# A change to a kernel

A Trainium2 kernel in Tile for eight cores. Each change is traced through the code before it is run; then its result is given, and at the end why.

## The inputs

From the reference program:

~~~python
kernel_name = 'mk_flamingo_gated_d1_seqx_r2_7198af'
~~~

The reference program's inputs, by name, type and shape, before any split over the cores:

~~~text
x: bfloat16 [8, 512, 512]
ctx_1024: bfloat16 [8, 512, 512]
g_xattn: bfloat16 [1]
g_ffn: bfloat16 [1]
L0_xattn_Wq: bfloat16 [512, 512]
L0_xattn_bq: bfloat16 [512]
L0_xattn_Wk: bfloat16 [512, 512]
L0_xattn_bk: bfloat16 [512]
L0_xattn_Wv: bfloat16 [512, 512]
L0_xattn_bv: bfloat16 [512]
L0_xattn_Wo: bfloat16 [512, 512]
L0_xattn_bo: bfloat16 [512]
L0_xattn_w1: bfloat16 [64, 3]
L0_xattn_b1: bfloat16 [64]
L0_xattn_w2: bfloat16 [64, 64]
L0_xattn_b2: bfloat16 [64]
L0_xattn_w3: bfloat16 [1, 64]
L0_xattn_b3: bfloat16 [1]
L0_ffn_w1: bfloat16 [2048, 512]
L0_ffn_w2: bfloat16 [512, 2048]
~~~

## The kernel

This version passes the check below.

~~~python
import math
import concourse.bass as bass
import concourse.tile as tile
from concourse import mybir
from concourse.masks import make_identity
BF = mybir.dt.bfloat16
F32 = mybir.dt.float32
U16 = mybir.dt.uint16
ALU = mybir.AluOpType
ACTF = mybir.ActivationFunctionType
AX = mybir.AxisListType
MAGIC = 12582912.0
EPS = 1e-5
LOG_T_MIN = math.log(0.1)
LOG_T_MAX = math.log(10.0)
def input_shard_spec():
    ax = ("core_a", "core_b", "hbm")
    return {"x": (ax, None, None), "ctx_1024": (ax, None, None)}
def kernel(tc, ins, outs):
    nc = tc.nc
    out = outs[0]
    V, A, G, T = nc.vector, nc.scalar, nc.gpsimd, nc.tensor
    ET = mybir.EngineType
    with (
        tc.sbuf_pool(name="const", bufs=1) as cp,
        tc.sbuf_pool(name="work", bufs=2) as wp,
        tc.sbuf_pool(name="epool", bufs=5) as ep,
        tc.manual_schedule(engines={ET.PE, ET.Activation, ET.DVE}),
    ):
        pE = tc.sbuf_pool(name="early", bufs=1)
        pe = pE.__enter__()
        x_t = [cp.tile([128, 512], BF, name=f"x{t}") for t in range(4)]
        for t in range(4):
            nc.scalar.dma_start(out=x_t[t][:], in_=ins["x"][0, t * 128:(t + 1) * 128, :])
        bq_b = cp.tile([128, 4], BF, name="bq_b")
        bk_b = cp.tile([128, 4], BF, name="bk_b")
        nc.scalar.dma_start(out=bk_b[:], in_=ins["L0_xattn_bk"][:].rearrange("(t p) -> p t", p=128))
        nc.scalar.dma_start(out=bq_b[:], in_=ins["L0_xattn_bq"][:].rearrange("(t p) -> p t", p=128))
        def tload(name, src, cols, rows, pool=cp):
            t = pool.tile([128, cols // 128, rows], BF, name=name)
            nc.sync.dma_start_transpose(out=t[:], in_=src)
            return t
        ctxT = tload("ctxT", ins["ctx_1024"][0], 512, 512, pe)
        WkT = tload("WkT", ins["L0_xattn_Wk"][:, :], 512, 512, pe)
        WqT = tload("WqT", ins["L0_xattn_Wq"][:, :], 512, 512, pe)
        WvT = tload("WvT", ins["L0_xattn_Wv"][:, :], 512, 512, pe)
        w1T = tload("w1T", ins["L0_ffn_w1"][:, :], 512, 2048)
        w2T = tload("w2T", ins["L0_ffn_w2"][:, :], 2048, 512)
        WoT = tload("WoT", ins["L0_xattn_Wo"][:, :], 512, 512)
        bv_b = cp.tile([128, 512], BF, name="bv_b")
        bo_b = cp.tile([128, 512], BF, name="bo_b")
        mw1_b = cp.tile([128, 64, 3], BF, name="mw1_b")
        mw1r = cp.tile([64, 3], BF, name="mw1r")
        mw2_b = cp.tile([64, 64], BF, name="mw2_b")
        sv_b = cp.tile([64, 4], BF, name="sv_b")
        gs_b = cp.tile([128, 3], BF, name="gs_b")
        D = nc.sync
        D.dma_start(out=bv_b[:], in_=ins["L0_xattn_bv"][:].partition_broadcast(128))
        D.dma_start(out=mw2_b[:], in_=ins["L0_xattn_w2"][:, :])
        D.dma_start(out=mw1_b[:], in_=ins["L0_xattn_w1"][:, :].rearrange("a b -> (a b)").partition_broadcast(128).rearrange("p (a b) -> p a b", b=3))
        D.dma_start(out=mw1r[:], in_=ins["L0_xattn_w1"][:, :])
        D.dma_start(out=sv_b[:, 0:1], in_=ins["L0_xattn_b1"][:].rearrange("(p o) -> p o", o=1))
        D.dma_start(out=sv_b[:, 1:2], in_=ins["L0_xattn_b2"][:].rearrange("(p o) -> p o", o=1))
        D.dma_start(out=sv_b[:, 2:3], in_=ins["L0_xattn_w3"][:, :].rearrange("o p -> p o"))
        for i, n in enumerate(("g_xattn", "g_ffn", "L0_xattn_b3")):
            D.dma_start(out=gs_b[:, i:i + 1], in_=ins[n][:].partition_broadcast(128))
        D.dma_start(out=bo_b[:], in_=ins["L0_xattn_bo"][:].partition_broadcast(128))
        ident = cp.tile([128, 128], BF, name="ident")
        make_identity(nc, ident[:])
        mhalf = cp.tile([128, 4], F32, name="mhalf")
        V.memset(mhalf[:], -0.5)
        ones = cp.tile([128, 128], BF, name="ones")
        V.memset(ones[:], 1.0)
        onesf = cp.tile([128, 128], F32, name="onesf")
        V.memset(onesf[:], 1.0)
        zeros = cp.tile([128, 512], BF, name="zeros")
        V.memset(zeros[:], 0.0)
        mask4 = cp.tile([128, 4], F32, name="mask4")
        V.memset(mask4[:], 0.0)
        for j in range(4):
            V.memset(mask4[32 * j:32 * j + 32, j:j + 1], 1.0)
        lnc = cp.tile([128, 1], F32, name="lnc")
        V.memset(lnc[:], math.log(math.sqrt(32.0) / 2.0))
        QTa = cp.tile([128, 8, 512], BF, name="QTa")
        KTa = cp.tile([128, 8, 512], BF, name="KTa")
        Va = cp.tile([128, 4, 16, 33], BF, name="Va")
        rs32 = 1.0 / math.sqrt(32.0)
        bqs = cp.tile([128, 4], F32, name="bqs")
        bks = cp.tile([128, 4], F32, name="bks")
        def rstd_of(mv, n, name):
            r = wp.tile([128, n], F32, name=name)
            ve = wp.tile([128, n], F32, name=name + "e")
            V.tensor_scalar(ve[:], mv, EPS, None, ALU.add)
            G.tensor_tensor(r[:], ve[:], mhalf[:, 0:n], ALU.pow)
            return r
        st = cp.tile([128, 4, 6], F32, name="st")
        mv = cp.tile([128, 4, 2], F32, name="mv")
        for t in range(4):
            V.bn_stats(st[:, t, :], x_t[t][:])
        for t in range(4):
            V.bn_aggr(mv[:, t, :], st[:, t, :])
        r1 = rstd_of(mv[:, :, 1], 4, "r1")
        V.tensor_copy(bks[:], bk_b[:])
        V.tensor_scalar(bqs[:], bq_b[:], rs32, None, ALU.mult)
        xn = pe.tile([128, 4, 512], BF, name="xn")
        xnT = pe.tile([128, 4, 512], BF, name="xnT")
        for t in range(4):
            V.tensor_scalar(xn[:, t, :], x_t[t][:], mv[:, t, 0:1], r1[:, t:t + 1], ALU.subtract, ALU.mult)
        for b in range(2):
            G.memset(KTa[64 * b + 32:64 * b + 64, :, :], 1.0)
            G.memset(QTa[64 * b + 32:64 * b + 64, :, :], 0.0)
        G.memset(Va[:, :, :, 32:33], 1.0)
        QT = cp.tile([128, 4, 512], BF, name="QT")
        KT = cp.tile([128, 4, 512], BF, name="KT")
        SQ = cp.tile([128, 4], F32, name="SQ")
        SK = cp.tile([128, 4], F32, name="SK")
        negm = cp.tile([128, 4, 16], F32, name="negm")
        Z1 = cp.tile([128, 4, 16], F32, name="Z1")
        rZ1 = cp.tile([128, 4, 16], F32, name="rZ1")
        ent = cp.tile([128, 16], F32, name="ent")
        junk = cp.tile([128, 128], F32, name="junk")
        pA = tc.psum_pool(name="psA", bufs=1)
        psA = pA.__enter__()
        def mt(shape, dt, name):
            return psA.tile(shape, dt, name=name, tag="m")
        def proj(W, src, g, name):
            p = mt([128, 512], F32, name)
            for i in range(4):
                T.matmul(p[:], W[:, i, g * 128:(g + 1) * 128], src[:, i, :], start=i == 0, stop=i == 3)
            return p
        def kproj(g):
            p = proj(WkT, ctxT, g, "pk")
            A.activation(KT[:, g, :], p[:], ACTF.Identity, bias=bks[:, g:g + 1], accum_out=SK[:, g:g + 1])
        def qproj(g):
            p = proj(WqT, xnT, g, "pq")
            A.activation(QT[:, g, :], p[:], ACTF.Identity, bias=bqs[:, g:g + 1], scale=rs32, accum_out=SQ[:, g:g + 1])
        def xtr(t):
            pt = psA.tile([128, 4, 128], BF, name="pt", tag="S", bufs=3)
            for i in range(4):
                T.transpose(pt[:, i, :], xn[:, t, i * 128:(i + 1) * 128], ident[:])
            (V.tensor_copy if t % 2 else A.copy)(xnT[:, :, t * 128:(t + 1) * 128], pt[:])
        steps = [(g, qt, u) for g in range(4) for qt in range(4) for u in range(2)]
        St, Et, Pt, Gt = {}, {}, {}, {}
        def p1_S(s):
            g, qt, u = steps[s]
            S = psA.tile([128, 2, 512], F32, name="S", tag="S", bufs=3)
            for jj in range(2):
                j = 2 * u + jj
                T.matmul(S[:, jj, :], QT[32 * j:32 * j + 32, g, qt * 128:(qt + 1) * 128], KT[32 * j:32 * j + 32, g, :], start=True, stop=True)
            St[s] = S
        def p1_max(s):
            g, qt, u = steps[s]
            h0 = 4 * g + 2 * u
            V.tensor_reduce(negm[:, qt, h0:h0 + 2], St[s][:], AX.X, ALU.max, negate=True)
        def p1_exp(s):
            g, qt, u = steps[s]
            h0 = 4 * g + 2 * u
            E = ep.tile([128, 2, 512], BF, name="E", tag="E")
            for jj in range(2):
                A.activation(E[:, jj, :], St[s][:, jj, :], ACTF.Exp, bias=negm[:, qt, h0 + jj:h0 + jj + 1], accum_out=Z1[:, qt, h0 + jj:h0 + jj + 1])
            Et[s] = E
        def p1_P(s):
            g, qt, u = steps[s]
            h0 = 4 * g + 2 * u
            V.reciprocal(rZ1[:, qt, h0:h0 + 2], Z1[:, qt, h0:h0 + 2])
            P = ep.tile([128, 2, 512], BF, name="P")
            for jj in range(2):
                G.tensor_scalar(P[:, jj, :], Et[s][:, jj, :], rZ1[:, qt, h0 + jj:h0 + jj + 1], 0.0, ALU.mult, ALU.add)
            Pt[s] = P
        def p1_gram(s):
            g, qt, u = steps[s]
            if s % 8 == 0:
                Gt[g] = psA.tile([128, 4, 128], F32, name="Gp", tag="g")
                T.matmul(Gt[g][:].rearrange("p a b -> p (a b)"), zeros[:, 0:128], zeros[:], start=True, stop=False, skip_group_check=True)
            for jj in range(2):
                for c in range(4):
                    pc = Pt[s][:, jj, c * 128:(c + 1) * 128]
                    T.matmul(Gt[g][:, 2 * u + jj, :], pc, pc, start=False, stop=(qt == 3 and c == 3), skip_group_check=True)
        def p1_ent(g):
            for j in range(4):
                V.tensor_tensor_reduce(junk[:], Gt[g][:, j, :], ident[:], 1.0, 0.0, ALU.mult, ALU.add, ent[:, 4 * g + j:4 * g + j + 1])
        def vproj(t):
            pv = mt([128, 512], F32, "pv")
            for i in range(4):
                T.matmul(pv[:], ctxT[:, i, t * 128:(t + 1) * 128], WvT[:, i, :], start=i == 0, stop=i == 3)
            V.tensor_tensor(Va[:, t, :, 0:32], pv[:].rearrange("p (h d) -> p h d", d=32), bv_b[:].rearrange("p (h d) -> p h d", d=32), ALU.add)
        w1f = w1T[:].rearrange("p a b -> p (a b)")
        w2f = w2T[:].rearrange("p a b -> p (a b)")
        wsp = {}
        def wabs(n, b):
            wf = (w1f, w2f)[n]
            if (n, b) == (0, 0):
                wsp[0] = mt([128, 2], F32, "wsp")
            absw = wp.tile([128, 2048], BF, name="absw", tag="absw")
            V.tensor_scalar(absw[:].bitcast(U16), wf[:, b * 2048:(b + 1) * 2048].bitcast(U16), 0x7FFF, None, ALU.bitwise_and)
            for i in range(16):
                T.matmul(wsp[0][:, n:n + 1], absw[:, i * 128:(i + 1) * 128], ones[:, 0:1], start=b == 0 and i == 0, stop=b == 3 and i == 15)
        sw = cp.tile([128, 2], F32, name="sw")
        rsw = cp.tile([128, 2], F32, name="rsw")
        swp = cp.tile([128, 2], F32, name="swp")
        sg = cp.tile([128, 2], F32, name="sg")
        tg = cp.tile([128, 2], F32, name="tg")
        gs = cp.tile([128, 3], F32, name="gs")
        def wscale():
            V.tensor_copy(swp[:], wsp[0][:])
            sp = mt([128, 2], F32, "sp")
            T.matmul(sp[:], onesf[:], swp[:], start=True, stop=True)
            V.tensor_scalar(sw[:], sp[:], 1.0 / (2048.0 * 512.0), EPS, ALU.mult, ALU.max)
            V.reciprocal(rsw[:], sw[:])
            V.tensor_scalar(sg[:], sw[:], 1.0 / 127.0, None, ALU.mult)
            V.tensor_scalar(sg[:, 1:2], sg[:, 1:2], tg[:, 1:2], None, ALU.mult)
        def tern(n, c):
            wc = (w1f, w2f)[n][:, c * 2048:(c + 1) * 2048]
            V.tensor_scalar(wc, wc, rsw[:, n:n + 1], 192.0, ALU.mult, ALU.add)
            V.tensor_scalar(wc, wc, 193.0, 191.0, ALU.min, ALU.max)
            if n == 0:
                V.tensor_scalar(wc, wc, 192.0, None, ALU.subtract)
            else:
                G.tensor_scalar(wc, wc, -192.0, 1.0, ALU.add, ALU.mult)
        W1F = cp.tile([128, 3, 64], F32, name="W1F")
        sv = cp.tile([64, 4], F32, name="sv")
        b1p = cp.tile([64, 1], F32, name="b1p")
        w3b = cp.tile([64, 128], F32, name="w3b")
        mw2T = cp.tile([64, 64], F32, name="mw2T")
        def small_prep():
            for f, sc in enumerate((1.0 / (512.0 * 512.0), -1.0 / 512.0, 1.0 / (512.0 * 511.0))):
                V.tensor_scalar(W1F[:, f, :], mw1_b[:, :, f], sc, None, ALU.mult)
            V.tensor_copy(sv[:, 0:3], sv_b[:, 0:3])
            V.tensor_scalar(b1p[:], mw1r[:, 2:3], -1.0 / (512.0 * 511.0), None, ALU.mult)
            V.tensor_tensor(b1p[:], b1p[:], sv[:, 0:1], ALU.add)
            V.tensor_scalar(w3b[:], ones[0:64, :], sv[:, 2:3], None, ALU.mult)
            V.tensor_copy(gs[:], gs_b[:])
            A.activation(tg[:], gs[:, 0:2], ACTF.Tanh)
            w2p = mt([64, 64], BF, "w2p")
            T.transpose(w2p[:], mw2_b[:], ident[0:64, 0:64])
            V.tensor_copy(mw2T[:], w2p[:])
        xb = cp.tile([128, 4, 512], F32, name="xb")
        def xb_prep(t):
            G.tensor_scalar(xb[:, t, :], bo_b[:], tg[:, 0:1], 0.0, ALU.mult, ALU.add)
            G.tensor_tensor(xb[:, t, :], xb[:, t, :], x_t[t][:], ALU.add)
        prod = cp.tile([128, 4], F32, name="prod")
        rm = cp.tile([128, 4, 4], F32, name="rm")
        def mean_feat():
            V.tensor_tensor(prod[:], SQ[:], SK[:], ALU.mult)
            for g in range(4):
                V.tensor_scalar(rm[:, g, :], mask4[:], prod[:, g:g + 1], None, ALU.mult)
        kproj(0)
        kproj(1)
        for t in range(4):
            xtr(t)
        qproj(0)
        p1_S(0)
        p1_max(0)
        kproj(2)
        p1_S(1)
        kproj(3)
        extras = {2: lambda: qproj(1), 5: lambda: qproj(2), 8: lambda: qproj(3),
                  10: small_prep,
                  11: lambda: vproj(0), 12: lambda: vproj(1), 13: lambda: vproj(2), 14: lambda: vproj(3),
                  16: lambda: wabs(0, 0), 17: lambda: wabs(0, 1), 19: lambda: wabs(0, 2), 20: lambda: wabs(0, 3),
                  22: lambda: wabs(1, 0), 23: lambda: wabs(1, 1), 25: lambda: wabs(1, 2), 26: lambda: wabs(1, 3),
                  28: wscale, 29: mean_feat}
        for s in range(32):
            if s + 2 < 32:
                p1_S(s + 2)
            if s + 1 < 32:
                p1_max(s + 1)
            p1_exp(s)
            if s >= 1:
                p1_P(s - 1)
            if s >= 3:
                p1_gram(s - 3)
                if (s - 3) % 8 == 7:
                    p1_ent((s - 3) // 8)
            if s in extras:
                extras[s]()
            if s == 10:
                for j in range(4):
                    dst = slice(64 * (j % 2), 64 * (j % 2) + 32)
                    nc.sync.dma_start(out=KTa[dst, j // 2::2, :], in_=KT[32 * j:32 * j + 32, :, :])
                    nc.sync.dma_start(out=QTa[dst, j // 2::2, :], in_=QT[32 * j:32 * j + 32, :, :])
        nmb = cp.tile([128, 4, 2, 8], BF, name="nmb")
        V.tensor_copy(nmb[:].rearrange("p q b t -> p q t b"), negm[:].rearrange("p q (t b) -> p q t b", b=2))
        mp = mt([16, 512], F32, "mp")
        for qt in range(4):
            T.matmul(mp[:, qt * 128:(qt + 1) * 128], nmb[:, qt, :, :].rearrange("p b t -> p (b t)"), ident[:], start=True, stop=True)
        MT = cp.tile([16, 512], BF, name="MT")
        V.tensor_copy(MT[:], mp[:])
        for b in range(2):
            nc.sync.dma_start(out=QTa[64 * b + 32:64 * b + 33, :, :], in_=MT[8 * b:8 * b + 8, :])
        p1_P(31)
        p1_gram(29)
        h1p = mt([64, 16], F32, "h1p")
        T.matmul(h1p[:], W1F[:, 0, :], rm[:].rearrange("p a b -> p (a b)"), start=True, stop=False)
        for qt in range(4):
            T.matmul(h1p[:], W1F[:, 1, :], negm[:, qt, :], start=False, stop=False)
        p1_gram(30)
        tern(0, 0)
        p1_gram(31)
        p1_ent(3)
        T.matmul(h1p[:], W1F[:, 2, :], ent[:], start=False, stop=True)
        g1 = cp.tile([64, 16], F32, name="g1")
        A.activation(g1[:], h1p[:], ACTF.Gelu, bias=b1p[:])
        tern(0, 1)
        h2p = psA.tile([64, 16], F32, name="h2p", tag="g")
        T.matmul(h2p[:], mw2T[:], g1[:], start=True, stop=True)
        g2 = cp.tile([64, 16], F32, name="g2")
        A.activation(g2[:], h2p[:], ACTF.Gelu, bias=sv[:, 1:2])
        ltp = mt([128, 16], F32, "ltp")
        T.matmul(ltp[:], w3b[:], g2[:], start=True, stop=True)
        lt = cp.tile([128, 16], F32, name="lt")
        V.tensor_scalar(lt[:], ltp[:], gs[:, 2:3], LOG_T_MIN, ALU.add, ALU.max)
        V.tensor_scalar(lt[:], lt[:], LOG_T_MAX, None, ALU.min)
        ct = cp.tile([128, 8], F32, name="ct")
        for b in range(2):
            A.activation(ct[64 * b:64 * b + 64, :], lt[64 * b:64 * b + 64, b::2], ACTF.Exp, bias=lnc[64 * b:64 * b + 64, :], scale=-1.0)
        pA.__exit__(None, None, None)
        pE.__exit__(None, None, None)
        def qscale(t):
            qs = slice(t * 128, t * 128 + 128)
            for p in range(8):
                V.tensor_scalar(QTa[:, p, qs], QTa[:, p, qs], ct[:, p:p + 1], None, ALU.mult)
        pL = tc.sbuf_pool(name="late", bufs=1)
        every = pL.__enter__().tile([128, 4, 8, 512], BF, name="every")
        mine = [cp.tile([128, 512], BF, name=f"mine{t}") for t in range(4)]
        pB = tc.psum_pool(name="psB", bufs=2)
        psB = pB.__enter__()
        S2t, E2t, avt, attn_t, stt = {}, {}, {}, {}, {}
        def p2_S(i):
            t, p = divmod(i, 8)
            qs = slice(t * 128, t * 128 + 128)
            S2 = psB.tile([128, 2, 4, 128], F32, name="S2", tag="S2")
            for c in range(4):
                for b in range(2):
                    r = slice(64 * b, 64 * b + 64)
                    T.matmul(S2[:, b, c, :], KTa[r, p, c * 128:(c + 1) * 128], QTa[r, p, qs], start=True, stop=True)
            S2t[i] = S2
        def p2_exp(i):
            e = ep.tile([128, 2, 4, 128], BF, name="E2", tag="E")
            A.activation(e[:], S2t[i][:], ACTF.Exp)
            E2t[i] = e
        def p2_av(i):
            t, p = divmod(i, 8)
            if p == 0:
                attn_t[t] = wp.tile([128, 16, 32], BF, name="attn")
            if p % 4 == 0:
                avt[0] = psB.tile([128, 8, 33], F32, name="av", tag="av", bufs=2)
            av = avt[0]
            for b in range(2):
                h = 2 * p + b
                for c in range(4):
                    T.matmul(av[:, h % 8, :], E2t[i][:, b, c, :], Va[:, c, h, :], start=c == 0, stop=c == 3)
            if p % 4 == 3:
                half = p // 4
                rz = wp.tile([128, 8], F32, name="rz")
                V.reciprocal(rz[:], av[:, :, 32])
                V.tensor_tensor(attn_t[t][:, 8 * half:8 * half + 8, :], av[:, :, 0:32], rz[:].unsqueeze(2).to_broadcast([128, 8, 32]), ALU.mult)
        def pm(shape, dt, name):
            return psB.tile(shape, dt, name=name, tag="m")
        def tA(t):
            at = attn_t[t][:].rearrange("p h d -> p (h d)")
            pt = pm([128, 4, 128], BF, "pt1")
            for i in range(4):
                T.transpose(pt[:, i, :], at[:, i * 128:(i + 1) * 128], ident[:])
            aT = wp.tile([128, 4, 128], BF, name="aT")
            V.tensor_copy(aT[:], pt[:])
            po = pm([128, 512], F32, "po")
            for g in range(4):
                T.matmul(po[:], aT[:, g, :], WoT[:, g, :], start=g == 0, stop=g == 3)
            x1 = wp.tile([128, 512], F32, name="x1", bufs=3)
            V.scalar_tensor_tensor(x1[:], po[:], tg[:, 0:1], xb[:, t, :], ALU.mult, ALU.add)
            st2 = wp.tile([128, 6], F32, name="st2")
            mv2 = wp.tile([128, 2], F32, name="mv2")
            V.bn_stats(st2[:], x1[:])
            V.bn_aggr(mv2[:], st2[:])
            r2 = rstd_of(mv2[:, 1:2], 1, "r2")
            xc = wp.tile([128, 512], F32, name="xc")
            V.tensor_scalar(xc[:], x1[:], mv2[:, 0:1], None, ALU.subtract)
            am = wp.tile([128, 1], F32, name="am")
            V.tensor_reduce(am[:], xc[:], AX.X, ALU.max, apply_absolute_value=True)
            V.tensor_scalar(am[:], am[:], r2[:], EPS, ALU.mult, ALU.max)
            qs_ = wp.tile([128, 1], F32, name="qs_")
            V.reciprocal(qs_[:], am[:])
            V.tensor_scalar(qs_[:], qs_[:], r2[:], 127.0, ALU.mult, ALU.mult)
            xq = wp.tile([128, 512], BF, name="xq")
            V.tensor_scalar(xc[:], xc[:], qs_[:], MAGIC, ALU.mult, ALU.add)
            V.tensor_scalar(xq[:], xc[:], MAGIC, None, ALU.subtract)
            al = wp.tile([128, 1], F32, name="al")
            V.tensor_scalar(al[:], am[:], sg[:, 0:1], None, ALU.mult)
            stt[t] = dict(x1=x1, xq=xq, al=al)
        def tB0(t):
            d = stt[t]
            pt = pm([128, 4, 128], BF, "pt2")
            for i in range(4):
                T.transpose(pt[:, i, :], d["xq"][:, i * 128:(i + 1) * 128], ident[:])
            d["xqT"] = wp.tile([128, 4, 128], BF, name="xqT")
            V.tensor_copy(d["xqT"][:], pt[:])
            d["H"] = wp.tile([128, 2048], F32, name="H")
            d["hm4"] = wp.tile([128, 4], F32, name="hm4")
        def tB1(t, n):
            d = stt[t]
            ph = pm([128, 512], F32, "ph")
            for i in range(4):
                T.matmul(ph[:], d["xqT"][:, i, :], w1T[:, i, n * 512:(n + 1) * 512], start=i == 0, stop=i == 3)
            hn = d["H"][:, n * 512:(n + 1) * 512]
            A.activation(hn, ph[:], ACTF.Gelu, scale=d["al"][:])
            V.tensor_reduce(d["hm4"][:, n:n + 1], hn, AX.X, ALU.max, apply_absolute_value=True)
        def tC1(t):
            d = stt[t]
            hm = wp.tile([128, 1], F32, name="hm")
            V.tensor_reduce(hm[:], d["hm4"][:], AX.X, ALU.max)
            V.tensor_scalar(hm[:], hm[:], EPS, None, ALU.max)
            hs = wp.tile([128, 1], F32, name="hs")
            V.reciprocal(hs[:], hm[:])
            V.tensor_scalar(hs[:], hs[:], 127.0, None, ALU.mult)
            d["hq"] = wp.tile([128, 2048], BF, name="hq")
            for n in range(4):
                sl = slice(n * 512, (n + 1) * 512)
                V.tensor_scalar(d["H"][:, sl], d["H"][:, sl], hs[:], MAGIC, ALU.mult, ALU.add)
                if n % 2:
                    G.tensor_scalar(d["hq"][:, sl], d["H"][:, sl], -MAGIC, 1.0, ALU.add, ALU.mult)
                else:
                    V.tensor_scalar(d["hq"][:, sl], d["H"][:, sl], MAGIC, None, ALU.subtract)
            d["be"] = wp.tile([128, 1], F32, name="be")
            V.tensor_scalar(d["be"][:], hm[:], sg[:, 1:2], None, ALU.mult)
            d["hqT"] = wp.tile([128, 16, 128], BF, name="hqT")
        def tC2(t, n):
            d = stt[t]
            pt = pm([128, 4, 128], BF, "pt3")
            for i in range(4):
                T.transpose(pt[:, i, :], d["hq"][:, (4 * n + i) * 128:(4 * n + i + 1) * 128], ident[:])
            V.tensor_copy(d["hqT"][:, 4 * n:4 * n + 4, :], pt[:])
        def tC3(t):
            d = stt[t]
            py = pm([128, 512], F32, "py")
            for i in range(16):
                T.matmul(py[:], d["hqT"][:, i, :], w2T[:, i, :], start=i == 0, stop=i == 15)
            V.scalar_tensor_tensor(mine[t][:], py[:], d["be"][:], d["x1"][:], ALU.mult, ALU.add)
        qscale(0)
        for t in range(4):
            xb_prep(t)
        p2_S(0)
        p2_S(1)
        for c in range(2, 4):
            tern(0, c)
        for c in range(4):
            tern(1, c)
        for t in range(1, 4):
            qscale(t)
        with tc.collective(replica_groups=[list(range(8))], shared_outs=[every[:]], sems=4) as cc:
            def send(t):
                cc.remote_dma_broadcast_einops(every[:, t], mine[t][:], remote_sem=cc.sems[t], repeat="R p f -> S p R f")
                cc.wait_inc(cc.sems[t], 16, acquire=[every[:, t]])
                nc.sync.dma_start(out=out[:, t * 128:(t + 1) * 128, :].rearrange("r p f -> p r f"), in_=every[:, t])
            def extra(t, p):
                if p == 0 and t >= 1:
                    tA(t - 1)
                if p == 1 and t >= 2:
                    tC2(t - 2, 0)
                    tC2(t - 2, 1)
                if p == 2 and t >= 2:
                    tC2(t - 2, 2)
                    tC2(t - 2, 3)
                    tC3(t - 2)
                    send(t - 2)
                if p == 4 and t >= 1:
                    tB0(t - 1)
                if p == 5 and t >= 1:
                    for n in range(4):
                        tB1(t - 1, n)
                    tC1(t - 1)
            for i in range(32):
                t, p = divmod(i, 8)
                p2_exp(i)
                p2_av(i)
                if i + 2 < 32:
                    p2_S(i + 2)
                extra(t, p)
            for p in range(8):
                extra(4, p)
            for n in range(4):
                tC2(3, n)
            tC3(3)
            send(3)
        pB.__exit__(None, None, None)
        pL.__exit__(None, None, None)
~~~

## The check

Each version is built for the chip and then run in the instruction-level simulator with its race detector on. The run must end, and the outputs must be finite and agree with the reference within bounds. A version can fail by a data race, a semaphore race, a deadlock, NaN or inf, wrong values, a read of memory that it has not written, or a refusal by the build. The simulator fills memory that was never written with NaN and refuses most reads of bytes that still belong to an earlier tile. Tile gives a tile its slot at its first write; tiles of one tag take their slots in the order in which the code first writes them, while other ready work may be reordered; a deadlock over slots is found when the kernel is built.

## Change 1, to the kernel above

~~~diff
--- before.py
+++ after.py
@@ -25,7 +25,7 @@
         tc.sbuf_pool(name="const", bufs=1) as cp,
         tc.sbuf_pool(name="work", bufs=2) as wp,
         tc.sbuf_pool(name="epool", bufs=5) as ep,
-        tc.manual_schedule(engines={ET.PE, ET.Activation, ET.DVE}),
+        tc.manual_schedule(engines={ET.PE, ET.Activation, ET.DVE, ET.Pool}),
     ):
         pE = tc.sbuf_pool(name="early", bufs=1)
         pe = pE.__enter__()
@@ -87,6 +87,8 @@
         rs32 = 1.0 / math.sqrt(32.0)
         bqs = cp.tile([128, 4], F32, name="bqs")
         bks = cp.tile([128, 4], F32, name="bks")
+        warm = cp.tile([128, 1], F32, name="warm")
+        A.activation(warm[:], lnc[:], ACTF.Exp)
         def rstd_of(mv, n, name):
             r = wp.tile([128, n], F32, name=name)
             ve = wp.tile([128, n], F32, name=name + "e")
@@ -107,8 +109,7 @@
         for t in range(4):
             V.tensor_scalar(xn[:, t, :], x_t[t][:], mv[:, t, 0:1], r1[:, t:t + 1], ALU.subtract, ALU.mult)
         for b in range(2):
-            G.memset(KTa[64 * b + 32:64 * b + 64, :, :], 1.0)
-            G.memset(QTa[64 * b + 32:64 * b + 64, :, :], 0.0)
+            G.memset(KTa[64 * b + 32:64 * b + 33, :, :], 1.0)
         G.memset(Va[:, :, :, 32:33], 1.0)
         QT = cp.tile([128, 4, 512], BF, name="QT")
         KT = cp.tile([128, 4, 512], BF, name="KT")
@@ -123,19 +124,19 @@
         psA = pA.__enter__()
         def mt(shape, dt, name):
             return psA.tile(shape, dt, name=name, tag="m")
-        def proj(W, src, g, name):
-            p = mt([128, 512], F32, name)
+        def proj(W, src, g, name, tag="m"):
+            p = psA.tile([128, 512], F32, name=name, tag=tag, bufs=3 if tag == "S" else 1)
             for i in range(4):
                 T.matmul(p[:], W[:, i, g * 128:(g + 1) * 128], src[:, i, :], start=i == 0, stop=i == 3)
             return p
         def kproj(g):
-            p = proj(WkT, ctxT, g, "pk")
+            p = proj(WkT, ctxT, g, "pk", "S")
             A.activation(KT[:, g, :], p[:], ACTF.Identity, bias=bks[:, g:g + 1], accum_out=SK[:, g:g + 1])
         def qproj(g):
-            p = proj(WqT, xnT, g, "pq")
+            p = proj(WqT, xnT, g, "pq", "S" if g == 0 else "m")
             A.activation(QT[:, g, :], p[:], ACTF.Identity, bias=bqs[:, g:g + 1], scale=rs32, accum_out=SQ[:, g:g + 1])
         def xtr(t):
-            pt = psA.tile([128, 4, 128], BF, name="pt", tag="S", bufs=3)
+            pt = psA.tile([128, 4, 128], BF, name="pt", tag="mg"[t % 2])
             for i in range(4):
                 T.transpose(pt[:, i, :], xn[:, t, i * 128:(i + 1) * 128], ident[:])
             (V.tensor_copy if t % 2 else A.copy)(xnT[:, :, t * 128:(t + 1) * 128], pt[:])
@@ -246,14 +247,14 @@
                 V.tensor_scalar(rm[:, g, :], mask4[:], prod[:, g:g + 1], None, ALU.mult)
         kproj(0)
         kproj(1)
+        kproj(2)
         for t in range(4):
             xtr(t)
+        kproj(3)
         qproj(0)
         p1_S(0)
         p1_max(0)
-        kproj(2)
         p1_S(1)
-        kproj(3)
         extras = {2: lambda: qproj(1), 5: lambda: qproj(2), 8: lambda: qproj(3),
                   10: small_prep,
                   11: lambda: vproj(0), 12: lambda: vproj(1), 13: lambda: vproj(2), 14: lambda: vproj(3),
@@ -332,7 +333,7 @@
             S2 = psB.tile([128, 2, 4, 128], F32, name="S2", tag="S2")
             for c in range(4):
                 for b in range(2):
-                    r = slice(64 * b, 64 * b + 64)
+                    r = slice(64 * b, 64 * b + 33)
                     T.matmul(S2[:, b, c, :], KTa[r, p, c * 128:(c + 1) * 128], QTa[r, p, qs], start=True, stop=True)
             S2t[i] = S2
         def p2_exp(i):
@@ -437,14 +438,13 @@
                 T.matmul(py[:], d["hqT"][:, i, :], w2T[:, i, :], start=i == 0, stop=i == 15)
             V.scalar_tensor_tensor(mine[t][:], py[:], d["be"][:], d["x1"][:], ALU.mult, ALU.add)
         qscale(0)
-        for t in range(4):
-            xb_prep(t)
         p2_S(0)
         p2_S(1)
         for c in range(2, 4):
             tern(0, c)
         for c in range(4):
             tern(1, c)
+            xb_prep(c)
         for t in range(1, 4):
             qscale(t)
         with tc.collective(replica_groups=[list(range(8))], shared_outs=[every[:]], sems=4) as cc:
~~~

### Trace

1. The hunks, in order.
 - Hunk 1: `ET.Pool` joins the `manual_schedule` engines, so the Pool queue keeps the order of the code.
 - Hunk 2: new tile `warm` [128,1] F32 in `cp`, written by `A.activation(warm[:], lnc[:], ACTF.Exp)`.
 - Hunk 3: the `KTa` memset shrinks from partitions 64b+32..64b+63 to the single partition 64b+32. The `QTa` memset of 64b+32..64b+63 is removed.
 - Hunk 4: `proj` takes a tag. `kproj` and `qproj(0)` move to PSUM tag `S` (bufs 3), and `xtr` moves from `S` to tags `m` and `g`.
 - Hunk 5: `kproj(2)` moves ahead of `xtr`, and `kproj(3)` ahead of `qproj(0)`.
 - Hunk 6: the `p2_S` contraction slice becomes 64b..64b+32, which is 33 rows.
 - Hunk 7: `xb_prep(c)` moves into the `tern(1, c)` loop.

2. Pool order. Can Pool in code order close a cycle? Its stream is the `make_identity` work, the `pow` of `r1`, three memsets, two `P` scalings per step, the `tern(1, c)` tails with `xb_prep(c)`, then the `pow` of each `r2` and the odd quarters of `hq`. `pow` needs `mhalf` and `ve`, both written earlier on Vector. `P` has 5 slots under its own tag. `P(5)` is traced at step s=6, before `p1_gram(3)` of that step, and needs the slot of `P(0)`, whose last reader `p1_gram(0)` was traced at s=3. At the end, `P(31)` needs `P(26)`, read by `p1_gram(26)` at s=29. Every need points backward in the code, so no cycle arises. Which engine carries the collective's sends and waits is not visible in the printed lines; each core's send precedes its own wait, so code order shows no cycle there either.

3. `warm`. `lnc` is filled by `V.memset(lnc[:], ...)` above the new line, so the read has a writer. The operands are SBUF fp32 on ScalarE, which is legal. Nobody reads `warm` afterwards. It adds 4 bytes per partition before padding, a small growth.

4. PSUM tags. `S` holds [128,2,512] F32, 4 KiB or 2 banks, times 3 slots = 6 banks; `m` and `g` have one bank each, so the total is 8. A [128,512] F32 projection (2 KiB) fits in an `S` slot. The `bufs` value passed is 3 for `S` and 1 for `m`, matching the other uses. A `pt` of 4×128 bf16 is 1 KiB and fits in one bank.

5. Slot order by hand. `kproj(0..2)` take S0, S1, S2. `xtr(0..3)` take m, g, m, g, so `xtr(2)` waits for the ScalarE copy of `xtr(0)`. `kproj(3)` takes S0 after the activation of `kproj(0)`, `qproj(0)` takes S1, `p1_S(0)` S2, `p1_S(1)` S0 and `p1_S(2)` S1. `p1_S(2)` waits for the `qproj(0)` activation, traced earlier. `p1_S(3)`, at s=1, needs S2, released by `p1_max(0)` and `p1_exp(0)`, the latter traced at s=0. The first `Gp` takes `g` at s=3, after the last `pt`. `wsp` takes `m` at s=16; `wscale` reads it at s=28 before `sp` needs the slot. No user of `m` comes between: `mean_feat` uses none. This closes without a cycle.

6. Reordered projections. `kproj(3)` reads `WkT`, `ctxT` and `bks`, all written earlier. `qproj(0)` reads all of `xnT`, written by the four `xtr`. `KT[:, 3]` is complete well before the copies to `KTa` at s=10. Nothing is moved ahead of its writer.

7. The 33-row contraction. For b=0 the operands are rows 0..32, for b=1 rows 64..96. Rows 64b..64b+31 of `KTa` and `QTa` come from the s=10 DMAs: j=0..3 write `dst` starting at 0, 64, 0, 64, with `j // 2::2` covering pair indices 0,2,4,6 or 1,3,5,7. Row 64b+32 of `KTa` is 1.0 by the memset. Row 64b+32 of `QTa` comes from `nc.sync.dma_start(out=QTa[64 * b + 32:64 * b + 33, :, :], in_=MT[8 * b:8 * b + 8, :])`. Start partitions 0 and 64 match what the Trainium skill on TensorE states about tile positions at 0/32/64/96. The two row tiles write different banks, since b strides 4·128·4 = 2048 bytes. The matmuls therefore read only written rows, provided those rows stay finite.

8. Does anything else read rows 33..63 and 97..127? For `KTa`, the only reader is `p2_S` with the narrowed slice, so that tile is clean. For `QTa` there is another reader, which the diff leaves alone: `V.tensor_scalar(QTa[:, p, qs], QTa[:, p, qs], ct[:, p:p + 1], None, ALU.mult)`. Its input is `QTa[:, ...]`, all 128 partitions.

9. Who writes those partitions of `QTa` before `qscale(0)`? The s=10 DMAs write 0..31 and 64..95. The `MT` DMA writes 32 and 96. The removed memset was the only writer of 33..63 and 97..127. `QTa` is a one-slot tile in `cp`, open from the beginning, so nothing else supplies data under that name. At the first trip (t=0, p=0) the instruction reads `QTa[33:64, 0, 0:128]` and `QTa[97:128, 0, 0:128]`, 62 partitions of never-written bytes. The middle trip t=2, p=4 and the last t=3, p=7 do the same for their columns.

10. Could it be harmless because the results go unused? Per partition the multiply is independent (the Trainium skill on VectorE: each partition lane is an independent pipeline with no cross-lane path), so rows 0..32 and 64..96 stay right, and `p2_S` never consumes the poisoned rows. Outputs would be numerically right. But the check fails a version for reading memory it has not written, and those bytes are NaN fill. The read is certain on every schedule.

11. `xb_prep` moved. `tg` is written by `small_prep` at s=10; `bo_b` and `x_t` earlier still. `xb[:, t, :]` is read first by `tA(0)` inside the collective loop, traced after all four `xb_prep`. Data order holds.

12. Weighing. The tag moves, Pool order, reorderings and 33-row matmuls close. The one certain fault is `qscale(0)` reading partitions 33..63 and 97..127 of `QTa`, left without a writer by the removed memset. It should surface as a read of never-written memory; the same event could alternatively be labelled as NaN on the way, and a pass remains possible only if unused NaN lanes are tolerated.

Verdict before the run: it reads memory that it has not written, or goes out of bounds (chance of passing: 7 in 100).

### Result

The version read memory that it had not written, or went out of bounds.

~~~text
concourse.bass_interp.WorkerFailure: Worker process crashed during simulation: 1 (exit code 1), 2 (exit code 1), 3 (exit code 1), 4 (exit code 1), 5 (exit code 1), 6 (exit code 1), 7 (exit code 1), 8 (exit code 1)
Worker 1 raised RuntimeError: Attempt to read data for sbuf tensor QTa_173 (id: 33) accessed memory that's partially uninitialized
(The other workers' errors are in this exception's `raised`, and on stderr.)
~~~

## Trying a fix

Steps 8 and 9 found this fault: worker 1's partially uninitialized `QTa_173` is `QTa`, whose partitions 33..63 and 97..127 `qscale` reads without a writer. Scaling only the two 33-row ranges that `p2_S` consumes keeps the removed memset out; restoring it would undo that line.

~~~diff
--- before.py
+++ after.py
@@ -321,5 +321,7 @@
             qs = slice(t * 128, t * 128 + 128)
             for p in range(8):
-                V.tensor_scalar(QTa[:, p, qs], QTa[:, p, qs], ct[:, p:p + 1], None, ALU.mult)
+                for b in range(2):
+                    r = slice(64 * b, 64 * b + 33)
+                    V.tensor_scalar(QTa[r, p, qs], QTa[r, p, qs], ct[r, p:p + 1], None, ALU.mult)
         pL = tc.sbuf_pool(name="late", bufs=1)
         every = pL.__enter__().tile([128, 4, 8, 512], BF, name="every")
~~~

Rows 0..31 and 64..95 come from the copies at s=10, rows 32 and 96 from `MT`, so every scaled row has a writer, and `p2_S` reads exactly those rows. Operands and `ct` start together at partition 0 or 64. The Vector instructions of `qscale` rise from 32 to 64, with no new tile or slot. The remaining risk is a fault in the Pool order or the 33-row matmuls that the first failure hid; it looks small. Chance of passing: 88 in 100.

The patched version passed the check.

The run confirms that scaling partitions 0..32 and 64..96 alone leaves no unwritten read; it does not test the patched version on a chip. The patch cures the fault and keeps the removed memset out, adding no ordering against Pool. It gives up the single full-height multiply: `qscale` issues 64 Vector instructions where it issued 32.

## Why change 1 failed

The deciding rule, that a Vector instruction may not read bytes never written even when the result goes unused, comes from the check's text and the simulator's refusal. Before the change, the `QTa` memset gave the rows between the copied ones a value, so the full-height multiply was safe.

On a chip, likely only the checker objects: the VectorE page of the Trainium skill makes each partition lane independent, and the narrowed matmuls never take the unwritten rows, so stray values there would reach no output (not run).

The trace in hindsight. The forecast was right. Step 9 decided it: after step 8 found the untouched full-height reader, it counted the writers of `QTa`. Step 10's doubt, whether an unused NaN lane is tolerated, is settled: the simulator stops at the read. The patched version's pass also bears out steps 2, 5 and 7: the Pool order, the tag moves and the 33-row matmuls ran together without a second fault, though none was tested alone.

In step 5, the `mean_feat` cited for s=16 to s=28 comes at s=29, outside that span; what carries the point is that `wabs` is the only one of the `extras` before `wscale` there, that it takes a slot of `m` once, at s=16, and that the `p1_` functions take none. Step 2 left open which engine carries the collective's sends and waits. For the waits the question is misplaced: `cc.wait_inc` as written here executes nothing and holds no engine, and this core's later reads and writes of `every[:, t]` wait for the count. The fault does not rest on either.

To carry over. When a change drops a fill because one reader was narrowed, list every other reader of that tile, full-height in-place updates included, and check that each partition they read still has a writer before the read.
